# A change to a kernel

A Trainium2 kernel in Tile for eight cores. Each change is traced through the code before it is run; then its result is given, and at the end why.

## The reference

~~~python
import numpy as np
import jax
import jax.numpy as jnp
def _softmax(x, axis=-1):
    return jax.nn.softmax(x, axis=axis)
def _gelu(x):
    return jax.nn.gelu(x, approximate=True)
def _silu(x):
    return jax.nn.silu(x)
def _sigmoid(x):
    return jax.nn.sigmoid(x)
def _layernorm(x, axis=-1, eps=1e-05):
    m = jnp.mean(x, axis=axis, keepdims=True)
    v = jnp.var(x, axis=axis, keepdims=True)
    return (x - m) / jnp.sqrt(v + eps)
def _scatter_add(tgt, idx, src, axis=0):
    return tgt.at[idx].add(src)
def _segment_sum(src, seg, n):
    return jax.ops.segment_sum(src, seg, n)
kernel_name = 'mk_rec_standalone_d1_rec_r8_6adf0b'
def setup_float32(seed: int=0):
    np.random.seed(seed)
    _w = jnp.asarray
    def _rec_inputs():
        import jax
        import jax.numpy as jnp
        _rk = jax.random.key(0)
        r_x = -0.000611745 + 1.00059 * jax.random.normal(jax.random.fold_in(_rk, 1), (512, 39, 64), jnp.float32)
        return r_x
    r_x = _rec_inputs()
    def _L0_rec_setup():
        import jax, jax.numpy as jnp
        import numpy as np
        B, M, D = (1024, 39, 64)
        H1, H2 = (128, 128)
        def _cin_forward(x, Ws):
            x0 = x
            h = x
            outs = []
            for W in Ws:
                h = jnp.einsum('bid,bjd,ijh->bhd', x0, h, W)
                outs.append(h)
            out = jnp.concatenate(outs, axis=1)
            return out.sum(axis=-1)
        key = jax.random.key(0)
        kx, k0, k1 = jax.random.split(key, 3)
        x = jax.random.normal(kx, (B, M, D), dtype=jnp.float32)
        W0 = jax.random.uniform(k0, (M, M, H1), minval=-0.05, maxval=0.05, dtype=jnp.float32)
        W1 = jax.random.uniform(k1, (M, H1, H2), minval=-0.05, maxval=0.05, dtype=jnp.float32)
        return {'x': x, 'W0': W0, 'W1': W1}
    _L0_rec_all = _L0_rec_setup()
    _L0_rec_in = {k: v for k, v in _L0_rec_all.items() if k in ('W0', 'W1')}
    del _L0_rec_all
    return {'r_x': r_x, 'L0_rec_W0': _L0_rec_in['W0'], 'L0_rec_W1': _L0_rec_in['W1']}
def reference_float32(r_x, L0_rec_W0, L0_rec_W1):
    import jax
    import jax.numpy as jnp
    def _L0_rec_ref(x, W0, W1):
        import jax, jax.numpy as jnp
        import numpy as np
        B, M, D = (1024, 39, 64)
        H1, H2 = (128, 128)
        def _cin_forward(x, Ws):
            x0 = x
            h = x
            outs = []
            for W in Ws:
                h = jnp.einsum('bid,bjd,ijh->bhd', x0, h, W)
                outs.append(h)
            out = jnp.concatenate(outs, axis=1)
            return out.sum(axis=-1)
        return _cin_forward(x, (W0, W1))
    y = _L0_rec_ref(r_x, L0_rec_W0, L0_rec_W1)
    return y
_drawn_inputs = setup_float32
def setup_float32(seed=0):
    import zlib
    import numpy as np
    out = dict(_drawn_inputs(seed))
    spreads = {}
    factors = {}
    for name, (base, spread) in spreads.items():
        noise = np.random.default_rng([zlib.crc32(name.encode()), seed]).standard_normal(out[name].shape)
        drawn = base * np.exp(spread * noise) if base else spread * noise
        out[name] = jnp.asarray(drawn.astype(out[name].dtype))
    for name, factor in factors.items():
        out[name] = (out[name] * factor).astype(out[name].dtype)
    return out
def setup_inputs():
    return {k: jnp.asarray(v).astype(jnp.bfloat16) for k, v in setup_float32(0).items()}
def reference(**inputs):
    out = reference_float32(**{k: v.astype(jnp.float32) for k, v in inputs.items()})
    return jax.tree.map(lambda v: v.astype(jnp.bfloat16), out)
~~~

## The kernel

This version passes the check below.

~~~python
import concourse.bass as bass
import concourse.tile as tile
from concourse import mybir
BF = mybir.dt.bfloat16
F32 = mybir.dt.float32
NB, M, D, H = 64, 39, 64, 128
XW = 60
NQ = 800
GT = 4
NG = 8
NS = 20
PRUN = 1.5
GLAG = 1.2
def input_shard_spec():
    return {"r_x": (("core_a", "core_b", "hbm"), None, None)}
def mkap(base, off, dims):
    return bass.AP(base.tensor, base.offset + off, [list(base.ap[0])] + [list(d) for d in dims])
def kernel(tc, ins, outs):
    nc = tc.nc
    x, w0, w1 = ins["r_x"], ins["L0_rec_W0"], ins["L0_rec_W1"]
    out = outs[0]
    ALU = mybir.AluOpType
    COPY = mybir.ActivationFunctionType.Copy
    with (
        tc.sbuf_pool(name="const", bufs=1) as cp,
        tc.sbuf_pool(name="pp", bufs=3) as pp,
        tc.sbuf_pool(name="tp", bufs=4) as tp,
        tc.psum_pool(name="pst", bufs=3) as pst,
        tc.psum_pool(name="psg", bufs=1) as psg,
        tc.psum_pool(name="pss", bufs=1) as pss,
    ):
        xi = cp.tile([M, NB, D], BF, name="xi")
        wa = cp.tile([M, M, H], BF, name="wa")
        wb = cp.tile([M, M, H], BF, name="wb")
        w1s = cp.tile([H, M, H], BF, name="w1s")
        def xdma(eng, lo, hi):
            eng.dma_start(out=xi[:, lo:hi, :], in_=x[lo:hi, :, :].rearrange("b i d -> i b d"))
        xdma(nc.sync, 0, 8)
        xdma(nc.scalar, 8, 16)
        nc.sync.dma_start(out=wb[:, :, :], in_=w0[:, :, :])
        nc.scalar.dma_start(out=wa[:, 0:16, :], in_=w0[0:16, :, :].rearrange("a b h -> b a h"))
        xdma(nc.sync, 16, 32)
        nc.scalar.dma_start(out=wa[:, 16:39, :], in_=w0[16:39, :, :].rearrange("a b h -> b a h"))
        xdma(nc.sync, 32, 64)
        nc.sync.dma_start(out=w1s[:, :, :], in_=w1[:, :, :].rearrange("i j h -> j i h"))
        ident = cp.tile([128, 128], BF, name="ident")
        nc.gpsimd.memset(ident[:], 1.0)
        nc.gpsimd.affine_select(out=ident[:], in_=ident[:], pattern=[[1, 128]], compare_op=ALU.is_equal, fill=0.0, base=0, channel_multiplier=-1)
        sel = cp.tile([M, 58], BF, name="sel")
        nc.gpsimd.tensor_copy(sel[:, 0:19], ident[0:M, 20:39])
        nc.gpsimd.tensor_copy(sel[:, 19:58], ident[0:M, 0:M])
        xl = cp.tile([128, 32, XW], BF, name="xl")
        nc.vector.memset(xl[:, :, 58:60], 1.0)
        wq = cp.tile([128, NQ], BF, name="wq")
        nc.gpsimd.memset(wq[:, 640:800], 0.0)
        CS = [0, 128, 256, 384, 512, 640, 672]
        ws = cp.tile([128, 7, H], BF, name="ws")
        nc.gpsimd.memset(ws[:, 6, :], 0.0)
        gsb = cp.tile([128, NB, 40], BF, name="gsb")
        def evac(eng, dst, src):
            if eng == "act":
                nc.scalar.activation(dst, src, COPY)
            else:
                nc.vector.tensor_copy(dst, src)
        def evc(n):
            return {"act": (61 + n) / 1200.0 + 0.02, "dve": (62 + n) / 960.0 + 0.02}
        tasks = []
        class Task:
            def __init__(self, name, engs, prio, deps, emit, at=0.0, takes=None, frees=()):
                self.name, self.engs, self.prio, self.deps, self.emit = name, engs, prio, [d for d in deps if d], emit
                self.at, self.takes, self.frees, self.end, self.eng = at, takes, frees, None, None
                tasks.append(self)
        st = {}
        SEM = 0.12
        xev = {}
        for k, (t0, n, at) in enumerate(((0, 4, 11.1), (4, 4, 11.4), (8, 8, 13.8), (16, 8, 15.8), (24, 8, 15.8))):
            def mm(eng, t0=t0, n=n, k=k):
                ps = pss.tile([128, 8, 64], F32, name="ps_s")
                st["x", k] = ps
                for j in range(n):
                    t = t0 + j
                    nc.tensor.matmul(ps[:, j, 0:58], lhsT=xi[:, 2 * t:2 * t + 2, :].rearrange("p b d -> p (b d)"), rhs=sel[:, :], start=True, stop=True)
            def ev(eng, t0=t0, n=n, k=k):
                evac(eng, xl[:, t0:t0 + n, 0:58], st["x", k][:, 0:n, 0:58])
            g = t0 // 4
            m = Task(f"xm{k}", {"pe": 0.05 * n}, g - 1.0, [], mm, at=at, takes="pss")
            e = Task(f"xe{k}", evc(58 * n), g - 1.0, [m], ev, frees=("pss",))
            for t in range(t0, t0 + n):
                xev[t // 4] = e
        wadd = []
        for c in range(5):
            ni = 8 if c < 4 else 7
            def mm(eng, c=c, ni=ni, o=0):
                if o == 0:
                    st["w", c] = psg.tile([128, 8, 64], F32, name="ps_g")
                for il in range(ni):
                    i = 8 * c + il
                    for src in (wb, wa):
                        nc.tensor.matmul(st["w", c][:, il, 0:58], lhsT=src[:, i, :], rhs=sel[:, :], start=src is wb, stop=src is wa)
            def ev(eng, c=c, ni=ni):
                ps = st["w", c]
                dst, o = wq[:], 19 + 8 * c
                d1, s1 = mkap(dst, c * 160 + 8, [[8, NS - 1], [1, ni]]), mkap(ps[:, 0, :], o - 1, [[-1, NS - 1], [65, ni]])
                d0, s0 = mkap(dst, c * 160, [[1, ni]]), mkap(ps[:, 0, :], o, [[65, ni]])
                evac(eng, d1, s1)
                if eng == "act":
                    nc.scalar.activation(d0, s0, COPY, scale=0.5)
                else:
                    nc.vector.tensor_scalar_mul(d0, s0, 0.5)
            m = Task(f"wm{c}", {"pe": 0.1 * ni}, -3, [], mm, at=13.3 if c < 2 else 14.9, takes="psg")
            wadd.append(Task(f"we{c}", {"act": 0.27, "dve": 0.32}, -3, [m], ev, frees=("psg",)))
        def wtm(eng):
            st["wt"] = pss.tile([128, 7, 128], BF, name="ps_s")
            for c in range(7):
                nc.tensor.transpose(st["wt"][:, c, :], wq[:, CS[c]:CS[c] + 128], ident[:, :])
        def wse(eng):
            evac(eng, ws[:, 0:6, :], st["wt"][:, 0:6, :])
            evac(eng, ws[96:128, 6, :], st["wt"][96:128, 6, :])
        wt = Task("wt", {"pe": 0.5}, -3, wadd, wtm, takes="pss")
        wsv = Task("wsv", {"act": 0.86, "dve": 1.1}, -3, [wt], wse, frees=("pss",))
        BATCH = {0: 1, 1: 1, 2: 2, 4: 2, 6: 2}
        pt = {}
        npend = {}
        for g0, n in BATCH.items():
            for k in range(5):
                def pr(eng, g0=g0, n=n, k=k):
                    if k == 0:
                        st["P", g0] = pp.tile([128, 8, NQ], BF, name="P")
                    xb = 19 + g0 * GT * XW + 8 * k
                    nc.vector.tensor_tensor(mkap(st["P", g0][:], 160 * k, [[NQ, n * GT], [8, NS], [1, 8]]),
                                            mkap(xl[:], xb, [[XW, n * GT], [0, NS], [1, 8]]),
                                            mkap(xl[:], xb, [[XW, n * GT], [-1, NS], [1, 8]]), ALU.mult)
                prev = pt.get((g0, k - 1))
                pt[g0, k] = Task(f"p{g0}.{k}", {"dve": (66 + n * GT * 80) / 960.0}, g0 - PRUN, [xev[g0], xev[g0 + n - 1], prev], pr,
                                 takes="pp" if k == 0 else None)
        gev = {}
        for g in range(NG):
            g0 = max(k for k in BATCH if k <= g)
            te = []
            for part, (a, b) in enumerate(((0, 3), (3, 6), (6, 7))):
                pool = "pst"
                def tm(eng, g=g, g0=g0, a=a, b=b, part=part):
                    if part == 0:
                        st["T", g] = tp.tile([128, 7, 2, GT, 40], BF, name="T")
                    P = st["P", g0]
                    ps = pst.tile([128, 2, 512], F32, name="ps_t")
                    st["t", g, part] = ps
                    for t in range(GT):
                        for c in range(a, b):
                            for h in range(2):
                                o = (c - a) * 160 + t * 40
                                nc.tensor.matmul(ps[:, h, o:o + 40], lhsT=P[64 * h:64 * h + 64, (g - g0) * GT + t, CS[c]:CS[c] + 128],
                                                 rhs=xl[64 * h:64 * h + 64, g * GT + t, 19:59], start=True, stop=True)
                def tv(eng, g=g, a=a, b=b, part=part):
                    n = b - a
                    evac(eng, st["T", g][:, a:b, :, :, :].rearrange("p c h t i -> p h c (t i)"),
                         st["t", g, part][:, :, 0:160 * n].rearrange("p h (c f) -> p h c f", c=n))
                m = Task(f"T{g}.{part}", {"pe": (0.30 if part < 2 else 0.1)}, g + part * 0.01, [pt[g0, 2 if part == 0 else 4]] + [te[-1].deps[0] if te else None], tm,
                         takes=pool, frees=(("pp",) if part == 2 and (g == NG - 1 or g + 1 in BATCH) else ()))
                te.append(Task(f"te{g}.{part}", evc(320 * (b - a)), g + part * 0.01, [m], tv, frees=(pool,)))
            def gm(eng, g=g):
                T = st["T", g]
                ps = psg.tile([128, 2, GT, 40], F32, name="ps_g")
                st["G", g] = ps
                for c in range(7):
                    nc.tensor.matmul(ps[:, :, :, :].rearrange("p h t i -> p (h t i)"), lhsT=ws[:, c, :],
                                     rhs=T[:, c, :, :, :].rearrange("p h t i -> p (h t i)"), start=c == 0, stop=c == 6)
            def gv(eng, g=g):
                evac(eng, gsb[:, 8 * g:8 * g + 8, :].rearrange("p (t h) i -> p h t i", h=2), st["G", g][:, :, :, :])
            m = Task(f"G{g}", {"pe": 1.15}, g + GLAG, te + [wsv, gev.get(g - 1)], gm, takes="psg")
            gev[g] = Task(f"ge{g}", evc(320), g, [m], gv, frees=("psg",))
        caps = {"pst": 3, "psg": 1, "pss": 1, "pp": 3}
        freeq = {k: [0.0] * v for k, v in caps.items()}
        clock = {"pe": 10.9, "dve": 9.0, "act": 11.0, "pool": 11.0}
        pending = list(tasks)
        order = []
        pemode = False
        while pending:
            best = None
            for t in pending:
                if any(d.end is None for d in t.deps):
                    continue
                if t.takes and not freeq[t.takes]:
                    continue
                for e, dur in t.engs.items():
                    r = max([t.at] + [d.end + (0.0 if d.eng == e else SEM) for d in t.deps])
                    if t.takes:
                        r = max(r, min(freeq[t.takes]) + SEM)
                    s0 = max(r, clock[e])
                    if e == "pe":
                        mode = t.name[0] == "T"
                        if mode != pemode:
                            dur += 0.11
                    key = (s0 if s0 > clock[e] else clock[e], t.prio, s0 + dur)
                    if best is None or key < best[0]:
                        best = (key, t, e, s0, dur)
            _, t, e, s0, dur = best
            if t.takes:
                freeq[t.takes].remove(min(freeq[t.takes]))
            t.end, t.eng = s0 + dur, e
            clock[e] = t.end
            for f in t.frees:
                freeq[f].append(t.end)
            pending.remove(t)
            if e == "pe":
                pemode = t.name[0] == "T"
            order.append(t)
            t.emit(e)
        ps2 = pss.tile([128, 64], F32, name="ps_s")
        for i in range(M):
            nc.tensor.matmul(ps2[:, :], lhsT=w1s[:, i, :], rhs=gsb[:, :, i], start=i == 0, stop=i == M - 1)
        o2 = cp.tile([128, 64], BF, name="o2")
        nc.vector.tensor_copy(o2[:], ps2[:, :])
        pso = pss.tile([64, 256], BF, name="ps_s")
        o1 = cp.tile([128, 64], BF, name="o1")
        nc.vector.tensor_copy(o1[:], gsb[:, :, 39])
        nc.tensor.transpose(pso[:, 0:128], o1[:], ident[:, :])
        nc.tensor.transpose(pso[:, 128:256], o2[:], ident[:, :])
        mine = cp.tile([64, 256], BF, name="mine")
        nc.vector.tensor_copy(mine[:], pso[:, :])
        every = cp.tile([64, 8, 256], BF, name="every")
        with tc.collective(replica_groups=[list(range(8))], shared_outs=[every[:]], sems=1) as cc:
            (recv,) = cc.sems
            cc.remote_dma_broadcast_einops(every[:], mine[:], remote_sem=recv, repeat="R p f -> S p R f")
            cc.wait_inc(recv, 16, acquire=[every[:]])
        nc.sync.dma_start(out=out[:, :].rearrange("(r p) f -> p r f", r=8), in_=every[:])
~~~

## The check

Each version is built for the chip and then run in the instruction-level simulator with its race detector on. The run must end, and the outputs must be finite and agree with the reference within bounds. A version can fail by a data race, a semaphore race, a deadlock, NaN or inf, wrong values, a read of memory that it has not written, or a refusal by the build. The simulator fills memory that was never written with NaN and refuses most reads of bytes that still belong to an earlier tile. Tile gives a tile its slot at its first write; tiles of one tag take their slots in the order in which the code first writes them, while other ready work may be reordered; a deadlock over slots is found when the kernel is built. The race detector takes semaphore waits and drains, with what follows from them, as order. Queue order serves between TensorE's matmuls and transposes, except in the row-tile case below; on another engine it does not order a compute instruction's write after an earlier compute instruction's read, whatever the distance. It also counts as data races, when nothing orders them, two engines on one PSUM bank and 32-partition quadrant, reads included; two matmuls from different row tiles of one tiling mode into one bank and quadrant; and two Pool instructions in which different Q7 cores both read or both write the same 16 partitions, the cores being counted from each operand's start partition. A wait on an engine's compute instruction covers its earlier compute instructions. Most reads of SBUF or PSUM bytes last written under another tensor's name are refused, padding included.

## Change 1, to the kernel above

~~~diff
--- before.py
+++ after.py
@@ -11,6 +11,7 @@
 NS = 20
 PRUN = 1.5
 GLAG = 1.2
+WARM = 18.0
 def input_shard_spec():
     return {"r_x": (("core_a", "core_b", "hbm"), None, None)}
 def mkap(base, off, dims):
@@ -36,11 +37,11 @@
         def xdma(eng, lo, hi):
             eng.dma_start(out=xi[:, lo:hi, :], in_=x[lo:hi, :, :].rearrange("b i d -> i b d"))
         xdma(nc.sync, 0, 8)
-        xdma(nc.scalar, 8, 16)
-        nc.sync.dma_start(out=wb[:, :, :], in_=w0[:, :, :])
-        nc.scalar.dma_start(out=wa[:, 0:16, :], in_=w0[0:16, :, :].rearrange("a b h -> b a h"))
+        nc.scalar.dma_start(out=wb[:, :, :], in_=w0[:, :, :])
+        xdma(nc.sync, 8, 16)
+        nc.scalar.dma_start(out=wa[:, 16:39, :], in_=w0[16:39, :, :].rearrange("a b h -> b a h"))
+        nc.sync.dma_start(out=wa[:, 0:16, :], in_=w0[0:16, :, :].rearrange("a b h -> b a h"))
         xdma(nc.sync, 16, 32)
-        nc.scalar.dma_start(out=wa[:, 16:39, :], in_=w0[16:39, :, :].rearrange("a b h -> b a h"))
         xdma(nc.sync, 32, 64)
         nc.sync.dma_start(out=w1s[:, :, :], in_=w1[:, :, :].rearrange("i j h -> j i h"))
         ident = cp.tile([128, 128], BF, name="ident")
@@ -49,6 +50,8 @@
         sel = cp.tile([M, 58], BF, name="sel")
         nc.gpsimd.tensor_copy(sel[:, 0:19], ident[0:M, 20:39])
         nc.gpsimd.tensor_copy(sel[:, 19:58], ident[0:M, 0:M])
+        dm = cp.tile([128, 512], BF, name="dm")
+        nc.vector.memset(dm[:].bitcast(mybir.dt.uint32), 0)
         xl = cp.tile([128, 32, XW], BF, name="xl")
         nc.vector.memset(xl[:, :, 58:60], 1.0)
         wq = cp.tile([128, NQ], BF, name="wq")
@@ -73,7 +76,7 @@
         st = {}
         SEM = 0.12
         xev = {}
-        for k, (t0, n, at) in enumerate(((0, 4, 11.1), (4, 4, 11.4), (8, 8, 13.8), (16, 8, 15.8), (24, 8, 15.8))):
+        for k, (t0, n, at) in enumerate(((0, 4, 11.1), (4, 4, 12.5), (8, 8, 15.2), (16, 8, 16.1), (24, 8, 16.1))):
             def mm(eng, t0=t0, n=n, k=k):
                 ps = pss.tile([128, 8, 64], F32, name="ps_s")
                 st["x", k] = ps
@@ -88,36 +91,50 @@
             for t in range(t0, t0 + n):
                 xev[t // 4] = e
         wadd = []
-        for c in range(5):
-            ni = 8 if c < 4 else 7
-            def mm(eng, c=c, ni=ni, o=0):
-                if o == 0:
-                    st["w", c] = psg.tile([128, 8, 64], F32, name="ps_g")
-                for il in range(ni):
-                    i = 8 * c + il
-                    for src in (wb, wa):
-                        nc.tensor.matmul(st["w", c][:, il, 0:58], lhsT=src[:, i, :], rhs=sel[:, :], start=src is wb, stop=src is wa)
-            def ev(eng, c=c, ni=ni):
-                ps = st["w", c]
-                dst, o = wq[:], 19 + 8 * c
-                d1, s1 = mkap(dst, c * 160 + 8, [[8, NS - 1], [1, ni]]), mkap(ps[:, 0, :], o - 1, [[-1, NS - 1], [65, ni]])
-                d0, s0 = mkap(dst, c * 160, [[1, ni]]), mkap(ps[:, 0, :], o, [[65, ni]])
-                evac(eng, d1, s1)
+        wjobs = (((0, 1), "pst"), ((2, 3), "pst"), ((4,), "pss"))
+        wm_b = []
+        for k, (cs, pool) in enumerate(wjobs):
+            def mb(eng, k=k, cs=cs, pool=pool):
+                ps = st["w", k] = pst.tile([128, 2, 512], F32, name="ps_t") if pool == "pst" else pss.tile([128, 1, 512], F32, name="ps_s")
+                for j, c in enumerate(cs):
+                    for il in range(8 if c < 4 else 7):
+                        nc.tensor.matmul(ps[:, j, 64 * il:64 * il + 58], lhsT=wb[:, 8 * c + il, :], rhs=sel[:, :], start=il == 0, stop=False)
+            def ma(eng, k=k, cs=cs):
+                ps = st["w", k]
+                for j, c in enumerate(cs):
+                    for il in range(8 if c < 4 else 7):
+                        nc.tensor.matmul(ps[:, j, 64 * il:64 * il + 58], lhsT=wa[:, 8 * c + il, :], rhs=sel[:, :], start=False, stop=il == (7 if c < 4 else 6))
+            def ev(eng, k=k, cs=cs):
+                ps, n, c0 = st["w", k], len(cs), cs[0]
+                ni = 8 if c0 < 4 else 7
+                o = 19 + 8 * c0
+                evac(eng, mkap(wq[:], c0 * 160 + 8, [[160, n], [8, NS - 1], [1, ni]]), mkap(ps[:, 0, :], o - 1, [[520, n], [-1, NS - 1], [65, ni]]))
+                d0, s0 = mkap(wq[:], c0 * 160, [[160, n], [1, ni]]), mkap(ps[:, 0, :], o, [[520, n], [65, ni]])
                 if eng == "act":
                     nc.scalar.activation(d0, s0, COPY, scale=0.5)
                 else:
                     nc.vector.tensor_scalar_mul(d0, s0, 0.5)
-            m = Task(f"wm{c}", {"pe": 0.1 * ni}, -3, [], mm, at=13.3 if c < 2 else 14.9, takes="psg")
-            wadd.append(Task(f"we{c}", {"act": 0.27, "dve": 0.32}, -3, [m], ev, frees=("psg",)))
-        def wtm(eng):
-            st["wt"] = pss.tile([128, 7, 128], BF, name="ps_s")
-            for c in range(7):
-                nc.tensor.transpose(st["wt"][:, c, :], wq[:, CS[c]:CS[c] + 128], ident[:, :])
-        def wse(eng):
-            evac(eng, ws[:, 0:6, :], st["wt"][:, 0:6, :])
-            evac(eng, ws[96:128, 6, :], st["wt"][96:128, 6, :])
-        wt = Task("wt", {"pe": 0.5}, -3, wadd, wtm, takes="pss")
-        wsv = Task("wsv", {"act": 0.86, "dve": 1.1}, -3, [wt], wse, frees=("pss",))
+            n = len(cs)
+            m1 = Task(f"wb{k}", {"pe": 0.25 * n}, -3, [], mb, at=12.7, takes=pool)
+            m2 = Task(f"wa{k}", {"pe": 0.25 * n}, -3, [m1], ma, at=13.6 if k == 0 else 15.0)
+            c1, c2 = evc(152 * n), evc(8 * n)
+            wadd.append(Task(f"we{k}", {e: c1[e] + c2[e] for e in c1}, -3, [m2], ev, frees=(pool,)))
+        wt, wsv = [], []
+        for k, (a, b) in enumerate(((0, 4), (4, 7))):
+            def wtm(eng, k=k, a=a, b=b):
+                ps = st["wt", k] = pst.tile([128, 2, 512], F32, name="ps_t")[:, 0, 0:256].bitcast(BF).rearrange("p (c h) -> p c h", c=4) if k == 0 else pss.tile([128, 4, 128], BF, name="ps_s")
+                for c in range(a, b):
+                    nc.tensor.transpose(ps[:, c - a, :], wq[:, CS[c]:CS[c] + 128], ident[:, :])
+            def wse(eng, k=k, a=a, b=b):
+                ps = st["wt", k]
+                if k == 0:
+                    evac(eng, ws[:, 0:4, :], ps[:, 0:4, :])
+                else:
+                    evac(eng, ws[:, 4:6, :], ps[:, 0:2, :])
+                    evac(eng, ws[96:128, 6, :], ps[96:128, 2, :])
+            pool = "pst" if k == 0 else "pss"
+            m = Task(f"wt{k}", {"pe": 0.1 * (b - a)}, -3, wadd, wtm, takes=pool)
+            wsv.append(Task(f"wv{k}", evc(512), -3, [m], wse, frees=(pool,)))
         BATCH = {0: 1, 1: 1, 2: 2, 4: 2, 6: 2}
         pt = {}
         npend = {}
@@ -160,52 +177,61 @@
                 te.append(Task(f"te{g}.{part}", evc(320 * (b - a)), g + part * 0.01, [m], tv, frees=(pool,)))
             def gm(eng, g=g):
                 T = st["T", g]
-                ps = psg.tile([128, 2, GT, 40], F32, name="ps_g")
+                ps = psg.tile([128, 512], F32, name="ps_g")[:, 0:320].rearrange("p (h t i) -> p h t i", h=2, t=GT)
                 st["G", g] = ps
                 for c in range(7):
                     nc.tensor.matmul(ps[:, :, :, :].rearrange("p h t i -> p (h t i)"), lhsT=ws[:, c, :],
                                      rhs=T[:, c, :, :, :].rearrange("p h t i -> p (h t i)"), start=c == 0, stop=c == 6)
             def gv(eng, g=g):
                 evac(eng, gsb[:, 8 * g:8 * g + 8, :].rearrange("p (t h) i -> p h t i", h=2), st["G", g][:, :, :, :])
-            m = Task(f"G{g}", {"pe": 1.15}, g + GLAG, te + [wsv, gev.get(g - 1)], gm, takes="psg")
+            m = Task(f"G{g}", {"pe": 1.15}, g + GLAG, te + wsv + [gev.get(g - 1)], gm, takes="psg")
             gev[g] = Task(f"ge{g}", evc(320), g, [m], gv, frees=("psg",))
         caps = {"pst": 3, "psg": 1, "pss": 1, "pp": 3}
         freeq = {k: [0.0] * v for k, v in caps.items()}
-        clock = {"pe": 10.9, "dve": 9.0, "act": 11.0, "pool": 11.0}
+        clock = {"pe": 9.4, "dve": 9.0, "act": 11.4, "pool": 11.0}
         pending = list(tasks)
         order = []
         pemode = False
-        while pending:
-            best = None
-            for t in pending:
-                if any(d.end is None for d in t.deps):
-                    continue
-                if t.takes and not freeq[t.takes]:
-                    continue
-                for e, dur in t.engs.items():
-                    r = max([t.at] + [d.end + (0.0 if d.eng == e else SEM) for d in t.deps])
-                    if t.takes:
-                        r = max(r, min(freeq[t.takes]) + SEM)
-                    s0 = max(r, clock[e])
-                    if e == "pe":
-                        mode = t.name[0] == "T"
-                        if mode != pemode:
-                            dur += 0.11
-                    key = (s0 if s0 > clock[e] else clock[e], t.prio, s0 + dur)
-                    if best is None or key < best[0]:
-                        best = (key, t, e, s0, dur)
-            _, t, e, s0, dur = best
-            if t.takes:
-                freeq[t.takes].remove(min(freeq[t.takes]))
-            t.end, t.eng = s0 + dur, e
-            clock[e] = t.end
-            for f in t.frees:
-                freeq[f].append(t.end)
-            pending.remove(t)
-            if e == "pe":
-                pemode = t.name[0] == "T"
-            order.append(t)
-            t.emit(e)
+        scr = psg.tile([128, 512], F32, name="ps_g")
+        with tc.manual_schedule():
+            while pending:
+                best = None
+                for t in pending:
+                    if any(d.end is None for d in t.deps):
+                        continue
+                    if t.takes and not freeq[t.takes]:
+                        continue
+                    for e, dur in t.engs.items():
+                        r = max([t.at] + [d.end + (0.0 if d.eng == e else SEM) for d in t.deps])
+                        if t.takes:
+                            r = max(r, min(freeq[t.takes]) + SEM)
+                        s0 = max(r, clock[e])
+                        if e == "pe":
+                            mode = t.name[0] == "T"
+                            if mode != pemode:
+                                dur += 0.11
+                        key = (s0 if s0 > clock[e] else clock[e], t.prio, s0 + dur)
+                        if best is None or key < best[0]:
+                            best = (key, t, e, s0, dur)
+                _, t, e, s0, dur = best
+                if e == "pe" and clock["pe"] < WARM:
+                    gap = s0 - clock["pe"]
+                    while gap > 0.15:
+                        n = min(512, int((gap + 0.05) * 1200) // 64 * 64)
+                        nc.tensor.matmul(scr[:, 0:n], lhsT=dm[:, 0:128], rhs=dm[:, 0:n], start=True, stop=True)
+                        gap -= n / 1200
+                        pemode = False
+                if t.takes:
+                    freeq[t.takes].remove(min(freeq[t.takes]))
+                t.end, t.eng = s0 + dur, e
+                clock[e] = t.end
+                for f in t.frees:
+                    freeq[f].append(t.end)
+                pending.remove(t)
+                if e == "pe":
+                    pemode = t.name[0] == "T"
+                order.append(t)
+                t.emit(e)
         ps2 = pss.tile([128, 64], F32, name="ps_s")
         for i in range(M):
             nc.tensor.matmul(ps2[:, :], lhsT=w1s[:, i, :], rhs=gsb[:, :, i], start=i == 0, stop=i == M - 1)
~~~

### Trace

**Step 1. Hunks in order.**
- `WARM = 18.0`: a host constant.
- DMAs: `wb` moves to the scalar queue, and `xi[8:16]` and `wa[0:16]` move to sync.
- `dm`: new const tile [128, 512] bf16, memset on Vector through a uint32 view.
- `xm` times only.
- `wjobs`: W sums move from `ps_g` to two `ps_t` tiles (2 banks each) and one `ps_s` tile, split into `wb{k}` and `wa{k}`; `we` now takes c in pairs.
- `wt` is split in two: c 0..3 in a `ps_t` tile, c 4..6 in a `ps_s` tile.
- `gm`: `ps_g` becomes [128, 512] with a view of 320 columns; the deps use the list `wsv`.
- Clocks change; `scr` takes tag `ps_g`; the loop runs under `tc.manual_schedule()`, with filler matmuls.

**Step 2. DMAs.** `wa[:, 0:16]` and `wa[:, 16:39]` still cover 39 columns. `xi` is loaded as 0:8, 8:16, 16:32, 32:64. `wb` is one whole load. Nothing is left unwritten. Tile places the completion waits, whichever queue issues.

**Step 3. Space.** PSUM: `pst` 3×2 banks, `psg` 1, `pss` 1, so 8 of 8. The new `ps_s` shape [128,1,512] F32 is 2048 bytes, and `ps_g` [128,512] F32 is 2048. SBUF grows by 1024 bytes per partition and stays near 110 KB.

**Step 4. `dm`.** `dm[:].bitcast(uint32)` is 256 words per partition, all 1024 bytes. The fillers read `dm[:, 0:128]` and `dm[:, 0:n]` with n ≤ 512, so the bytes are written under that name. The Trainium skill's Vector engine page describes zero memsets issued as uint32 as the same bytes.

**Step 5. Does dropping `start=True` per column block break the sums?** For k=0, j=0, il=0: `start=il == 0` clears the written-bits of bank 0 and writes columns 0..57. il=1 has start False on columns 64..121 with bits clear, so it overwrites. il=7 writes 448..505. For j=1, il=0 starts bank 1 itself. In `ma`, every block meets set bits and adds. The PSUM page of the Trainium skill gives exactly this: `first_mm` only on the first matmul in the bank, disjoint columns, later ones overwrite. Nothing else writes those banks between `mb` and `ma`, since the slot is held until `we`. For k=2, c=4, `stop` falls at il=6, the last block. The order among the matmuls is TensorE program order.

**Step 6. Evacuation indices.** The element wanted for i=8c+il and shift d is column 64·il + 19 + i − d of bank j. The source is `o-1` + 520j − s + 65·il with d = s+1. Since 520 = 512 + 8, j=1 gives c = c0+1. First: i=0, d=19 gives column 0. Last: i=38, d=1 gives 56, and d=0 gives 57. All lie within the 58 written. The destination is c0·160 + 160j + 8d + il. For c=4, il=7 keeps the Pool memset zero. Partition plus three dims was already the size of operands used here. The paired read crosses two banks of one tile, both finished by PE.

**Step 7. Transposes.** `[:, 0, 0:256].bitcast(BF)` is 512 bf16, viewed as 4×128, in bank 0. `wt1` puts c=4,5,6 at indices 0,1,2; `ws[:, 4:6]` takes 0:2, and `ws[96:128, 6]` takes index 2. CS[6]=672, so rows 96..127 are columns 768..799. Both depend on all of `wadd`. The output dtype equals the input dtype, and the runs are even.

**Step 8. Row tiles.** A `ps_t` slot now serves K=39 and K=128 matmuls before T matmuls at partition 64 in bank 1. Can these meet in one bank? T waits for the slot's release, which covers the evacuation by ACT or DVE, and that waited for PE. So a semaphore chain stands between them. `scr` and `G` both use 128 rows.

**Step 9. Can `scr` deadlock against G in the one `ps_g` slot?** G0 needs `scr` released, so no filler may follow G0. Fillers need `clock["pe"] < WARM`. `wa1` starts at 15.0 or later and ends at 15.5; `we1` ends at about 16.05; `wt0` starts after about 16.2 and `wv0` adds about 0.5, so G0 cannot start before about 17. G0 lasts 1.15, so its end is past 18 and the clock never falls. A filler placed just before G0 comes before its first write. The first gap, 9.4 to 11.1, certainly writes `scr`. Loop termination: gap > 0.15 gives n ≥ 192.

**Step 10. Fixed order and slots.** Tasks are emitted only after their deps. `pst`, `pss`, `psg` and `pp` are gated by `freeq`, each take following an emitted release. For `pss`: x0, x1, then `wb2` holds it until `we2`; `wt1` and `xm2` follow, each freed by its own evac. No task that frees it needs another pss holder: `we2` needs only `wa2`, which takes nothing.
`pp`: does T3.2 free the slot before T2.2 is emitted? T2.2 has the lower prio and the same products, so it goes first.

**Step 11. `tp` has four slots and is not in `caps`.** With the order fixed, te4.0 must follow G0. Batch 2 needs `xm2`, which waits for pss past 16.3, so batch 2 products begin near 17 to 19, and batch 4 about 3.7 later. G0 is ready near 18 with prio 1.2 and G1 follows. T4 comes after about 22. In steady state two groups cost DVE 3.7 or more and G costs 1.15 each, so the lead stays under four.

**Step 12. `gm` view.** 320 = 2·4·40; regrouping gives contiguous columns 0..319 of one bank. `gv` reads the same view. `te + wsv + [...]` are lists, and `None` is filtered out.

**Step 13. `manual_schedule`.** Its body is not printed. The emitted order is topological on every engine, so keeping it forms no cycle.

**Step 14. Weighing.** No fault was found. The riskiest new access is the `wb` block with start False, closed by `start=il == 0` per bank. Next is `scr` against G0, closed by `clock["pe"] < WARM`. What remains is how the builder treats the fixed order. A pass is forecast.

Verdict before the run: it passes the check (chance of passing: 84 in 100).

### Result

The version passed the check.

## Why change 1 passed

A near version gave wrong values:

~~~text
AssertionError: relative error 6.033540e-01 > 2e-2
assert 0.6033539926289188 < 0.02
~~~

From that version to this one:

~~~diff
--- before.py
+++ after.py
@@ -99,10 +99,10 @@
                 for j, c in enumerate(cs):
                     for il in range(8 if c < 4 else 7):
-                        nc.tensor.matmul(ps[:, j, 64 * il:64 * il + 58], lhsT=wb[:, 8 * c + il, :], rhs=sel[:, :], start=True, stop=False, skip_group_check=True)
+                        nc.tensor.matmul(ps[:, j, 64 * il:64 * il + 58], lhsT=wb[:, 8 * c + il, :], rhs=sel[:, :], start=il == 0, stop=False)
             def ma(eng, k=k, cs=cs):
                 ps = st["w", k]
                 for j, c in enumerate(cs):
                     for il in range(8 if c < 4 else 7):
-                        nc.tensor.matmul(ps[:, j, 64 * il:64 * il + 58], lhsT=wa[:, 8 * c + il, :], rhs=sel[:, :], start=False, stop=True, skip_group_check=True)
+                        nc.tensor.matmul(ps[:, j, 64 * il:64 * il + 58], lhsT=wa[:, 8 * c + il, :], rhs=sel[:, :], start=False, stop=il == (7 if c < 4 else 6))
             def ev(eng, k=k, cs=cs):
                 ps, n, c0 = st["w", k], len(cs), cs[0]
~~~

The place most likely to break is the first pass of the W sums. Up to eight 58-column blocks share one PSUM bank, and within each job all `wb` matmuls (`mb`) come before its first `wa` matmul (`ma`). `start=il == 0` clears the bank's written-bits once, on its first matmul. Later `wb` blocks meet clear bits and overwrite disjoint columns, and every `wa` block then meets set bits and adds.

The near version had `start=True` on every `wb` block. The PSUM page states the rule: such a matmul clears the bits, not the data, of the whole 2 KiB bank on the quadrants it writes. After `mb` only the last block of each bank kept its bits. `ma`, with `start=False`, therefore overwrote the others: 7 of 8 blocks for c 0..3 and 6 of 7 for c=4, 34 of 39 in all. Those held the `wa` term alone. The values are finite and wrong, which fits `6.033540e-01 > 2e-2`. The message names no instruction, but the printed lines differ only in `start` on the `wb` matmul, in `stop` on the `wa` matmul, and in `skip_group_check=True`, which the near version carried on both. Of these, `start` is the flag that clears the written-bits; the PSUM page gives `last_mm` no observable effect.

The kernel before the change also used `start=src is wb` per block. It was safe because each block's `wa` matmul followed at once, before another start in that bank.

On a chip. No chip run of this version is shown, and a pass in the simulator leaves that open.

The trace in hindsight. Step 5 decided it: one start per bank, with the order of `wb` and `wa` blocks followed.

Step 9 is false in "ends at 15.5". `wa1` and `wa2` tie on start and priority, and the key's third entry picks `wa2` (0.25), so `wa1` ends at 15.75 or later. G0 only moves later, so the filler argument stands.

Step 11 is about right in "waits for pss past 16.3". `we2` needs only `wa2`. But by the model both evacuating engines are busy until near 15.8, and `xm2` starts near 16.4.

Step 10 leans on priority, though start time ranks first. It does not matter: of five batches in three slots, only the releases after T0.2 and T1.2 are used.

Step 13 rested on the unprinted `manual_schedule`. The pass settles that doubt and the slot doubts for the build and the simulator.

To carry over. When several accumulation groups in one PSUM bank are changed from finished one by one to interleaved, check that only the first matmul issued in that bank and quadrant carries `start`, and that the groups use disjoint columns.
